# A change to a kernel

A Trainium2 kernel in raw Bass. Each change is traced through the code before it is run; then its result is given, and at the end why.

## The inputs

From the reference program:

~~~python
kernel_name = 'mk_decoder_preln_d1_seqx_r4_1f12a7'
~~~

The reference program's inputs, by name, type and shape:

~~~text
x: float32 [4, 1024, 256]
ctx_1024: float32 [4, 77, 256]
itok_BxS_1_4095: int32 [4, 1024]
L0_attn_in_proj_w: float32 [1024, 256]
L0_attn_conv_w: float32 [512, 1, 4]
L0_attn_x_proj_w: float32 [96, 512]
L0_attn_dt_proj_w: float32 [512, 64]
L0_attn_dt_proj_b: float32 [512]
L0_attn_A_log: float32 [512, 16]
L0_attn_D: float32 [512]
L0_attn_out_proj_w: float32 [256, 512]
L0_xattn_Wq: float32 [256, 256]
L0_xattn_bq: float32 [256]
L0_xattn_Wk: float32 [256, 256]
L0_xattn_bk: float32 [256]
L0_xattn_Wv: float32 [256, 256]
L0_xattn_bv: float32 [256]
L0_xattn_Wo: float32 [256, 256]
L0_xattn_bo: float32 [256]
L0_ffn_gate_w: float32 [8, 256]
L0_ffn_gate_up_w: float32 [8, 2048, 256]
L0_ffn_down_w: float32 [8, 256, 1024]
~~~

## The kernel

This version passes the check below. Parts that the changes do not touch are left out, as marked.

~~~python
import numpy as np
import concourse.bass as bass
from concourse import mybir
from collections import namedtuple
from contextlib import ExitStack
F32, BF16, I32, U32 = mybir.dt.float32, mybir.dt.bfloat16, mybir.dt.int32, mybir.dt.uint32
ACT = mybir.ActivationFunctionType
ALU = mybir.AluOpType
AXX = mybir.AxisListType.X
P = 128
BANK = 512
EPS = 1e-5
# ... lines 13 to 16 left out
STEPS = PAIRS + SINGLES
# ... lines 18 to 21 left out
NSLOTS = 8 * 4096 + 2 * P * 40
# ... lines 23 to 73 left out
def offsets():
    found, at = {}, 0
    for name, width in STATE_MAP:
        found[name] = at
        at += width
    for under, names in [*ATTENTION_MAP.items(), *EXPERTS_MAP.items()]:
        at_name = found[under]
        for name, width in names:
            found[name] = at_name
# ... lines 83 to 90 stand in the diff
PoolSteps = namedtuple("PoolSteps", "gather scatter rest")
Parts = namedtuple("Parts", "load_constants spread_values fills fill angle fill_out_act fill_out_dve keep_chunks pool_program act_program dve_program pe_program first last")
def mamba_phase(nc, place, ident, x, in_w, conv_w, xproj_w, dtproj_w, dtproj_b, a_log, d_vec, out_w, ident_c, c_rows_dram, x1, attention):
    NB, T, DM = x.shape
    ED, KC = conv_w.shape
    N = a_log.shape[1]
    R = dtproj_w.shape[0]
    KD = DM // P
    KE = ED // P
    CT = BANK
    TI = CT // P
    HALVES = T // CT
    NCH = NB * HALVES
    STEPS = N * KE
    TOTAL = NCH * STEPS
    ONE_ROW, C0, B0 = R, R + 32, R + 32 + N
    A_RING, BXT, HC = 6, 3, 4
# ... lines 108 to 115 left out
    with ExitStack() as ctx:
        def sem(name):
            return ctx.enter_context(nc.semaphore(name))
# ... lines 119 to 133 left out
        xnT = place("m_xnT", [P, KD, CT])
# ... lines 135 to 151 left out
        ps = ctx.enter_context(nc.psum_tensor("m_ps", [P, 8, BANK], F32))
        parts = attention(sem, ident, ps)
        Y, BX, J = 0, 4, 6
# ... lines 155 to 159 left out
        xt_done, in_done, z_done = sem("m_xt_done"), sem("m_in_done"), sem("m_z_done")
        yt_done, xp_done, bt_done = sem("m_yt_done"), sem("m_xp_done"), sem("m_bt_done")
        dt_done, ut_done, out_done = sem("m_dt_done"), sem("m_ut_done"), sem("m_out_done")
        emptied = [sem("m_emptied0"), sem("m_emptied1")]
# ... lines 164 to 170 left out
        scan_done, hc_done, y_done, carried = sem("m_scan_done"), sem("m_hc_done"), sem("m_y_done"), sem("m_carried")
        d_done, gated = sem("m_d_done"), sem("m_gated")
        N_CONST = 16 * 9
        LN = 2 * TI + 2
        bank_of = {"XT": (0, 1), "IN": (0, 1, 0, 1), "YT": (0, 0, 0, 0), "Z": (1, 0, 1, 0), "XP": (1,),
# ... lines 176 to 213 left out
        nth, fills = {}, [0, 0]
        for h in range(0, NCH + 1):
            for kind, i in order:
                c = h - 1 if kind in ("YT", "OUT") else h if kind == "KV" else h + 1
                if 0 <= c < NCH and (kind != "KV" or h == NCH - 1):
                    nth[kind, c, i] = fills[bank_of[kind][i]]
                    fills[bank_of[kind][i]] += 1
        first_bank = {"XT": (J, J + 1), "IN": (Y, Y + 1, Y + 2, Y + 3), "Z": (J, J + 1, Y + 2, Y + 3), "XP": (Y,),
                      "BT": (Y + 1,), "DT": (J, J + 1, BX, BX + 1), "UT": (Y, J, J + 1, Y + 1)}
        first_emptied = {kind: sem(f"m_first_{kind.lower()}") for kind in first_bank}
        def bank(kind, c, i=0):
            return ps[:, J + bank_of[kind][i] if c or kind not in first_bank else first_bank[kind][i], :]
        def wait_emptied(eng, kind, c, i=0):
            if c == 0 and kind in first_bank:
                eng.wait_ge(first_emptied[kind], i + 1)
            else:
                eng.wait_ge(emptied[bank_of[kind][i]], nth[kind, c, i] + 1)
        def empties(ins, kind, c, i=0):
            ins.then_inc(first_emptied[kind] if c == 0 and kind in first_bank else emptied[bank_of[kind][i]], 1)
        def rows_of_pool(row):
            return row // N * len(POOL_STATES) + sum(n < row % N for n in POOL_STATES)
        def wait_bxT(eng, row):
            eng.wait_ge(bxT_ready, TI * (row - rows_of_pool(row)))
            if rows_of_pool(row):
                eng.wait_ge(bxT_made, TI * rows_of_pool(row))
        def slots(body, attend):
            for h in range(-2, NCH + 1):
                for s in range(STEPS):
# ... lines 242 to 248 stand in the diff
        def _(sp):
            sp.dma_start(x_in[:], xv[0]).then_inc(x_loaded, 16)
            sp.dma_start(ident[:], ident_c).then_inc(w_in_loaded, 16)
# ... lines 252 to 263 left out
            def load_c(h, g):
# ... lines 265 to 267 left out
                sp.dma_start(c_bc[:, g * G:(g + 1) * G, :],
                             src.unsqueeze(0).to_broadcast([P, G, CT])).then_inc(cb_loaded[g], 16)
            for h in range(-1, NCH + 1):
                has_p, has_e = h + 1 < NCH, h - 1 >= 0
                if h + 2 < NCH:
                    sp.wait_ge(xt_done, KD * (h + 2))
                    sp.dma_start(x_in[:], xv[h + 2]).then_inc(x_loaded, 16)
                if h == NCH - 1:
                    sp.wait_ge(z_done, TI * NCH)
                    sp.wait_ge(ut_done, KE * NCH)
                    sp.wait_ge(dt_done, KE * NCH)
                    sp.wait_ge(a_ready, STEPS * (NCH - 1))
                    wait_bxT(sp, N * (NCH - 1))
                    sp.wait_ge(x1_stored, 16 * 2)
                    parts.load_constants(sp)
# ... lines 283 to 286 left out
                if h == NCH:
                    sp.wait_ge(hc_done, TOTAL // 2)
                    sp.wait_ge(d_done, KE * NCH)
                    wait_emptied(sp, "KV", NCH - 1, 2)
                    wait_emptied(sp, "KV", NCH - 1, 3)
                    parts.spread_values(sp)
                if has_p:
                    wait_emptied(sp, "XP", h + 1)
                    sp.dma_start(c_rows(h), xd_rows[C0:C0 + N, :]).then_inc(c_stored, 16)
                    sp.wait_ge(c_stored, 16 * (h + 2))
                    for g in range(NG - 1):
                        load_c(h, g)
# ... lines 299 to 304 left out
            sp.wait_ge(x1_stored, 16 * NCH)
            parts.keep_chunks(sp)
        @block.gpsimd
        def _(pool):
# ... lines 309 to 314 left out
            def tail_sums(c):
# ... lines 316 to 321 left out
                for k in range(1, TAIL):
# ... lines 323 to 327 left out
                    p.tensor_tensor(tail_sum[:, :, 0:some], tail_sum[:, :, 0:some], tail_tmp[:, :, 0:some],
                                    ALU.add).then_inc(tail_step, 1)
            def scale_u(k):
# ... lines 331 to 341 left out
                p.tensor_tensor(bxT[:, row % BXT, i, :], uT[c % 2][:, i, :],
                                bT[:, c % 2, i, n:n + 1].to_broadcast([P, ED]), ALU.mult).then_inc(bxT_made, 1)
            def pair(k):
# ... lines 345 to 348 left out
                pool.wait_ge(scan_done, s + 2)
# ... lines 350 to 353 left out
                p.tensor_tensor(hc_ring[:, k % HC, :, :], h_ring[:, n % 2, e:e + 2, :],
                                c_bc[:, n, :].unsqueeze(1).to_broadcast([P, 2, CT]), ALU.mult).then_inc(hc_done, 1)
            def normalise(c):
                pool.wait_ge(rstd_ready, c + 1)
                for i in range(TI):
                    p.tensor_scalar(x_in[:, i, :], x_in[:, i, :], nmean[:, i:i + 1], rstd[:, i:i + 1],
                                    ALU.add, ALU.mult).then_inc(xn_ready, 1)
# ... lines 361 to 371 left out
            def slot(h, s, at, has_p, has_s, has_e):
# ... lines 373 to 534 left out
        def _(dve):
# ... lines 536 to 553 left out
            def conv(c, e, k):
# ... lines 555 to 567 left out
                ins = v.scalar_tensor_tensor(out=xc[:, e, k:CT], in0=src[:, 0:CT - k], scalar=wconv[:, e, tap:tap + 1],
# ... lines 569 to 580 left out
            def spread(c):
# ... lines 582 to 584 left out
                v.tensor_scalar(rstd[:], mv[:, :, 1], EPS, None, ALU.add).then_inc(ln_step, 1)
# ... lines 586 to 615 left out
            def slot(h, s, at, has_p, has_s, has_e):
# ... lines 617 to 629 left out
                if has_e and s in GATE_AT:
                    dve.wait_ge(y_done, STEPS * h)
                    dve.wait_ge(z_silu, h)
                    for i in (0, 1) if s == GATE_AT[0] else (2, 3):
                        z = zT[(h - 1) % 2][:, i, :]
                        v.tensor_tensor(z, ps[:, Y + i, :], z, ALU.mult).then_inc(gated, 1)
                if has_p:
# ... lines 637 to 640 left out
                    for i in range(TI):
                        if s == Z_OUT_AT[i]:
                            if i == 0 and c >= 2:
                                dve.wait_ge(yt_done, KE * (c - 1))
# ... lines 645 to 650 left out
                if h == NCH - 1 and s in ANGLE_AT:
                    parts.angle(dve, ANGLE_AT.index(s))
                if h == NCH - 1:
                    for i in range(2, 4):
                        if s == KV_OUT_AT[i]:
                            wait_emptied(dve, "KV", h, i - 2)
                            empties(parts.fill_out_dve(dve, i, bank("KV", h, i)), "KV", h, i)
                if has_e:
                    for i in range(2):
                        if s == OUT_OUT_AT[i]:
                            dve.wait_ge(out_done, 2 * (h - 1) + i + 1)
                            dve.wait_ge(res_loaded, 16 * h)
# ... lines 663 to 669 stand in the diff
            def begin(kind, c, i=0):
                if (kind, c, i) in nth and nth[kind, c, i]:
                    pe.wait_ge(emptied[bank_of[kind][i]], nth[kind, c, i])
                return bank(kind, c, i)
            def turned(out, src, done):
                for i in range(TI):
                    last = t.transpose(out[:, i * P:(i + 1) * P], src(i), ident[:])
                last.then_inc(done, 1)
            def bx(k):
# ... lines 679 to 681 left out
                if k >= 2:
                    pe.wait_ge(scan_done, k - 1)
                turned(ps[:, BX + k % 2, :], lambda i: bxT[:, row % BXT, i, e * P:(e + 1) * P], bx_done)
            def y(k):
                c, n, e = k // STEPS, k % STEPS // KE, k % KE
                pe.wait_ge(hc_done, k // 2 + 1)
                for i in range(TI):
                    if n == 0 and e == 0 and c > 0:
                        pe.wait_ge(gated, TI * (c - 1) + i + 1)
                    last = t.matmul(ps[:, Y + i, e * P:(e + 1) * P], hc_ring[:, k // 2 % HC, e % 2, i * P:(i + 1) * P],
                                    ident[:], is_transpose=True, start=(n == 0 and e == 0), stop=(n == N - 1),
                                    skip_group_check=True)
                last.then_inc(y_done, 1)
            def d_term(c, e):
                if c == 0 and e == 0:
                    pe.wait_ge(diag_ready, KE)
                for i in range(TI):
                    last = t.matmul(ps[:, Y + i, e * P:(e + 1) * P], xc[:, e, i * P:(i + 1) * P], diag[:, e, :],
                                    start=False, stop=False, skip_group_check=True)
                last.then_inc(d_done, 1)
# ... lines 702 to 704 left out
            def project_x(c, e, k):
                if e == 0 and k == 0:
                    wait_emptied(pe, "XT", c, 0)
                    wait_emptied(pe, "XT", c, 1)
                out = begin("IN", c, e) if k == 0 else bank("IN", c, e)
                last = t.matmul(out, w_in[:, k, e * P:(e + 1) * P], xnT[:, k, :], start=(k == 0), stop=(k == KD - 1))
                if k == KD - 1:
                    last.then_inc(in_done, 1)
            def project_z(c, i, k):
                out = begin("Z", c, i) if k == 0 else bank("Z", c, i)
                last = t.matmul(out, xnT[:, k, i * P:(i + 1) * P], w_in[:, k, ED:2 * ED], start=(k == 0),
                                stop=(k == KD - 1))
                if k == KD - 1:
                    last.then_inc(z_done, 1)
            def project_xc(c, k):
# ... lines 720 to 725 left out
                last = t.matmul(bank("XP", c), w_x[:, k, :], xc[:, k, :], start=(k == 0), stop=(k == KE - 1))
                if k == KE - 1:
                    last.then_inc(xp_done, 1)
# ... lines 729 to 760 left out
            def slot(h, s, at, has_p, has_s, has_e):
# ... lines 762 to 814 left out
                if has_e:
                    for i in range(TI):
                        for k in range(KE):
                            if s == OUT_AT[i // 2] + 2 * (i % 2) + k // 2:
# ... lines 819 to 822 left out
                                last = t.matmul(bank("OUT", h - 1, i // 2)[:, i % 2 * DM:(i % 2 + 1) * DM],
                                                ygT[:, k, i * P:(i + 1) * P], w_out[:, k, :], start=(k == 0),
                                                stop=(k == KE - 1))
                                if i % 2 == 1 and k == KE - 1:
                                    last.then_inc(out_done, 1)
            pe.wait_ge(w_in_loaded, 32)
            turn = parts.pe_program(pe)
            def attend(g):
                if g == ATTEND_AT[0, 2][0]:
# ... lines 832 to 838 stand in the diff
            slots(slot, attend)
def attention_parts(nc, place, weights, sem, ident, ps, experts, x1, ctx_t, pos, wq, wk, wv, wo, bq, bk, bv, bo, head_mask_c, v_mask_c,
                    inv_freq_c, gate_w, rank_c, route_c, rec_c, blank_c, steps_c, x2, xn2, spare, slots, tables):
    NBR, T, DM = x1.shape
    M = ctx_t.shape[1] // NBR
    NH, HD, E = 16, 16, gate_w.shape[1]
    HP = NH // 2
    KD = DM // P
    CH = BANK
    TI = CH // P
    NC = NBR * T // CH
    CB = T // CH
    HM = HP // 2 * M
    SCALE = HD ** -0.5
    UNITS = v_mask_c.shape[1]
    ROWS = [min(P, HP * M - g * P) for g in range(UNITS)]
    TWO_PI = 2 * np.pi
# ... lines 856 to 858 left out
    ROUND = 1.5 * 2 ** 23
    PI_IN = 3.1415925
    CAP = NBR * T
    NT = NC * TI
    HT = 2 * TI
    TOTAL = HT * NC
    HALVES = 2 * NC
    FIRST = -2 * HT
    P_RING, T_RING = 3, 3
    START = -HT
# ... lines 869 to 871 left out
    X_RING = 5
    xa = [place(f"t_xa{n}", [P, TI, DM]) for n in range(X_RING)]
    wq_sb, wk_sb, wv_sb, wo_sb = (place(f"t_{n}", [P, KD, DM]) for n in ("wq", "wk", "wv", "wo"))
    bq_bc, bv_bc, bo_bc = (place(f"t_{n}", [P, DM]) for n in ("bq", "bv", "bo"))
    gw_sb, bk_col = place("t_gw", [P, KD, E]), place("t_bk", [P, KD])
    mask, inv_freq = place("t_mask", [P, HP]), place("t_inv_freq", [P, HD // 2])
    v_rows = place("t_v_rows", [P, NBR, DM])
    kT, ctx = place("t_kT", [P, KD, NBR * M]), place("t_ctx", [P, KD, NBR * M])
    k_blk, v_all = place("t_k_blk", [P, KD, NBR, HP * M]), place("t_v_all", [P, NBR, UNITS, DM])
    v_mask = place("t_v_mask", [P, UNITS, HP])
    pos_i, pos_f = place("t_pos_i", [P, NC * TI], I32), place("t_pos_f", [P, NC * TI])
    ang, turns, sin_t, cos_t, tmp_t = (place(f"t_trig{i}", [P, NC * TI, HD // 2]) for i in range(5))
# ... lines 884 to 887 left out
    xn, xnT = place("t_xn", [P, TI, DM]), place("t_xnT", [P, KD, CH])
    q_in, q_rot = place("t_q", [P, TI, DM]), place("t_q_rot", [P, TI, DM])
    rope_a, rope_b = place("t_rope_a", [P, TI, NH, HD // 2]), place("t_rope_b", [P, TI, NH, HD // 2])
# ... lines 891 to 907 left out
    eid, first = place("t_eid", [1, STEPS]), place("t_first", [1, STEPS])
    S_BANK, J_BANK, O_BANK, T_BANK = 0, 4, 5, 6
    angle_consts, k_consts, consts = sem("t_angle_consts"), sem("t_k_consts"), sem("t_consts")
    k_done, k_blocks = sem("t_k_done"), sem("t_k_blocks")
    v_done, v_masked = sem("t_v_done"), sem("t_v_masked")
    v_spread = [sem("t_v_spread0"), sem("t_v_spread1")]
    trig_step, sin_done = sem("t_trig_step"), sem("t_sin_done")
    x_loaded = sem("t_x_loaded")
    ln1, log1, rstd1_ready, xn_ready = sem("t_ln1"), sem("t_log1"), sem("t_rstd1_ready"), sem("t_xn_ready")
    ln2, log2, rstd2_ready, xn2_ready = sem("t_ln2"), sem("t_log2"), sem("t_rstd2_ready"), sem("t_xn2_ready")
# ... lines 918 to 924 stand in the diff
    tr_done, tr_evac, pv_done, o_evac = sem("t_tr_done"), sem("t_tr_evac"), sem("t_pv_done"), sem("t_o_evac")
    lg_kept, chosen, gap_ready, gap_exp = sem("t_lg_kept"), sem("t_chosen"), sem("t_gap_ready"), sem("t_gap_exp")
    rk_done, rstep, placed, scattered = sem("t_rk_done"), sem("t_rstep"), sem("t_placed"), [sem("t_scattered0"), sem("t_scattered1")]
# ... lines 928 to 931 left out
    for u in range(UNITS):
        filled = 0
        while filled < ROWS[u]:
            row = (u * P + filled) % M
            runs.append((u, filled, row, min(M - row, ROWS[u] - filled)))
            filled += runs[-1][-1]
    N_ANGLE, N_K, N_CONST = 16 * 2, 16 * (3 + KD), 16 * 12
    LN, ROPE = 2 * TI + 1, 6
    jobs_at = [[("XT", 0, 1), ("XT", 1, 1)], [("Q", 0, 1)], [("Q", 1, 1), ("NT", 0, -2)],
                [("NT", 1, -2), ("RK", 0, -3)], [("LG", 0, -2)], [], [("OUT", 0, -1), ("QT", 0, 1)],
                [("OUT", 1, -1), ("QT", 1, 1)]]
# ... lines 943 to 953 stand in the diff
        return c if (g - offset) % HT == 0 and 0 <= c < NC else None
    def units(g):
        half, at = g // TI, g % TI
        found = [(half - 2, 4)] if at == 0 else [(half - 1, 0), (half - 1, 1)] if at == 1 else [(half - 1, at)]
        return [(h, u) for h, u in found if 0 <= h < HALVES]
    def products(g):
        half, at = g // TI, g % TI
        found = [(half - 2, 3)] if at == 0 else [(half - 2, 4)] if at == 1 else \
            [(half - 1, 0), (half - 1, 1)] if at == 2 else [(half - 1, 2)]
        return [(h, u) for h, u in found if 0 <= h < HALVES]
# ... lines 964 to 967 left out
    def probs_of(g):
        return probs[:, g // TI % P_RING, g % TI, :].rearrange("p (h m) -> p h m", m=M)
    def scores_of(g):
        two = ps[:, S_BANK + 2 * (g % 2):S_BANK + 2 * (g % 2) + 2, 0:HM]
        return two.rearrange("p a (h m) -> p a h m", m=M)
    job_bank = ps[:, J_BANK, :]
# ... lines 974 to 976 left out
    def late_bank(kind, c, i=0):
        return ps[:, (J_BANK, T_BANK + 1)[LATE[kind, c, i][0]], :]
    def wait_late(eng, kind, c, i=0):
        b, n = LATE[kind, c, i]
        eng.wait_ge(late[b], n + 1)
    def late_emptied(ins, kind, c, i=0):
        ins.then_inc(late[LATE[kind, c, i][0]], 1)
# ... lines 984 to 987 left out
    def load_x(sp, c):
        if c:
            sp.wait_ge(x_loaded, 16 * c)
        sp.dma_start(xa[c % X_RING][:], x1c[c]).then_inc(x_loaded, 16)
    def load_constants(sp):
# ... lines 993 to 1007 left out
        sp.dma_start(slots.rearrange("(p j) d -> p (j d)", p=P), blank_c).then_inc(blanked, 16)
        load_x(sp, 1)
    def spread_values(sp):
# ... lines 1011 to 1013 left out
    def fills(i):
        return KD if i < KD else 2 * KD
    def fill(pe, i, j, bank):
        t = nc.tensor
        n = j % KD
        if i < KD:
            pe.wait_ge(k_consts, N_K)
            ins = t.matmul(bank[:, 0:NBR * M], wk_sb[:, n, i * P:(i + 1) * P], ctx[:, n, :], start=(n == 0), stop=(n == KD - 1))
            if j == fills(i) - 1:
                ins.then_inc(k_done, 1)
        else:
            pe.wait_ge(consts, N_CONST)
            half = j // KD
            b = 2 * (i - KD) + half
            ins = t.matmul(bank[0:M, half * DM:(half + 1) * DM], ctx[:, n, b * M:(b + 1) * M], wv_sb[:, n, :],
                           start=(n == 0), stop=(n == KD - 1))
            if j == fills(i) - 1:
                ins.then_inc(v_done, 1)
    def angle(dve, n):
# ... lines 1033 to 1038 left out
        if n == 0:
            ins = v.tensor_copy(pos_f[:], pos_i[:])
        if n == 1:
            ins = v.tensor_tensor(ang[:], pos_f[:].unsqueeze(2).to_broadcast(wide),
                                  inv_freq[:].unsqueeze(1).to_broadcast(wide), ALU.mult)
        if n == 2:
            ins = v.tensor_scalar(turns[:], ang[:], 1 / TWO_PI, ROUND, ALU.mult, ALU.add)
        if n == 3:
            ins = v.tensor_scalar(turns[:], turns[:], ROUND, None, ALU.subtract)
        if n in (4, 5, 6):
            ins = v.scalar_tensor_tensor(out=ang[:], in0=turns[:], scalar=-(C1, C2, C3)[n - 4], in1=ang[:],
                                         op0=ALU.mult, op1=ALU.add)
        if n == 7:
            ins = v.tensor_scalar(ang[:], ang[:], PI_IN, -PI_IN, ALU.min, ALU.max)
        if n == 8:
            ins = v.scalar_tensor_tensor(out=tmp_t[:], in0=ang[:], scalar=-1.0, in1=ang[:], op0=ALU.mult, op1=ALU.min)
        if n == 9:
            ins = v.tensor_scalar(tmp_t[:], tmp_t[:], np.pi / 2, None, ALU.add)
        ins.then_inc(trig_step, 1)
    def fill_out_act(act, c, bank):
        act.wait_ge(k_consts, N_K)
        act.wait_ge(k_done, c + 1)
        return nc.scalar.activation(kT[:, c, :], bank[:, 0:NBR * M], ACT.Identity, bias=bk_col[:, c:c + 1])
    def fill_out_dve(dve, i, bank):
        j = i - KD
        dve.wait_ge(consts, N_CONST)
        dve.wait_ge(v_done, j + 1)
        return nc.vector.tensor_tensor(v_rows[0:M, 2 * j:2 * j + 2, :],
                                       bank[0:M, :].rearrange("p (i d) -> p i d", d=DM),
                                       bv_bc[0:M, :].unsqueeze(1).to_broadcast([M, 2, DM]), ALU.add)
    def keep_chunks(sp):
        for c in range(2, X_RING):
            load_x(sp, c)
        sp.wait_ge(zeroed, 1)
        for rows in spare:
            sp.dma_start(rows, zero_rows[:]).then_inc(blanked, 16)
        def keep_x2(c):
            if c < NC - 1:
                wait_emptied(sp, "OUT", c, 1)
# ... lines 1078 to 1082 left out
            sp.dma_start(x2c[c], xa[c % X_RING][:]).then_inc(x2_stored, 16)
# ... lines 1084 to 1088 left out
        for c in range(NC - 2):
            keep_x2(c)
            keep_xn2(c)
            if c + X_RING < NC:
                sp.wait_ge(x2_stored, 16 * (c + 1))
                load_x(sp, c + X_RING)
        sp.wait_ge(tabled, 3)
        sp.wait_ge(qt_done, KD * NC)
# ... lines 1097 to 1104 left out
        sp.wait_ge(s_done, TOTAL)
# ... lines 1106 to 1112 left out
        sp.wait_ge(out_done, 2 * NC)
# ... lines 1114 to 1120 left out
        sp.wait_ge(x2_stored, 16 * NC)
        sp.wait_ge(xn2_kept, 16 * NC)
        sp.wait_ge(nt_done, KD * NC)
        weights.load_w1(sp, 3)
# ... lines 1125 to 1130 stand in the diff
            pool.wait_ge(v_spread[1 if b else 0], 16 * len(runs))
            n = ROWS[u]
            v = v_all[0:n, b, u, :].rearrange("p (a h d) -> p a h d", a=2, d=HD)
            tt(v, v, v_mask[0:n, u, :].unsqueeze(1).unsqueeze(3).to_broadcast([n, 2, HP, HD]),
               ALU.mult).then_inc(v_masked, 1)
        def mask_values(b):
            for u in range(UNITS):
                mask_value(b, u)
        def normalise(g):
# ... lines 1140 to 1150 stand in the diff
                wait_emptied(pool, "Q", c, 0)
            if k:
# ... lines 1153 to 1165 stand in the diff
                pool.wait_ge(placed, c + 1)
                if c == 0:
                    pool.wait_ge(blanked, 16 * 3)
            nc.gpsimd.indirect_dma_start(
                out=slots, out_offset=bass.IndirectOffsetOnAxis(ap=pos_u[:, c % 2, k, i:i + 1], axis=0),
                in_=rec[:, c * TI + i, k, :], in_offset=None).then_inc(scattered[c % 2], 16)
        steps_of = ex.pool(pool)
        def drain():
            normalise(TOTAL - 1)
            for n in range(TOTAL - SCATTER_AT - C5 * HT + HT, 2 * TI):
# ... lines 1176 to 1183 left out
            pool.wait_ge(placed, NC)
# ... lines 1185 to 1187 left out
            pool.wait_ge(x2_stored, 16 * NC)
            steps_of.rest(1)
        def slot(g):
            if g == TOTAL:
                return drain()
            c, q = g // HT, g % HT
            if g == START:
                nc.gpsimd.memset(zero_rows[:], 0.0).then_inc(zeroed, 1)
                pool.wait_ge(consts, N_CONST)
            if g == -2:
# ... lines 1198 to 1204 stand in the diff
            if 0 <= c < NC and q == 1:
                pool.wait_ge(xn_ready, TI * c + TI)
                tt(xa[c % X_RING][:], xa[c % X_RING][:], bo_bc[:].unsqueeze(1).to_broadcast([P, TI, DM]),
                   ALU.add).then_inc(bo_added, 1)
# ... lines 1209 to 1216 left out
            if g == TOTAL - 2:
# ... lines 1218 to 1220 left out
        return slot
    def act_program(act):
# ... lines 1223 to 1233 left out
        def exps(g):
            act.wait_ge(max_done, g + 1)
            half = g // TI
            if half >= P_RING and g % TI == 0:
                act.wait_ge(tr_done, UNITS * (half - P_RING) + UNITS)
            src, dst = scores_of(g), probs_of(g)
            for h in range(HP):
                last = a.activation(dst[:, h, :], src[:, h // (HP // 2), h % (HP // 2), :], ACT.Exp,
                                    bias=nmax[:, g % 2, h:h + 1])
            last.then_inc(exp_done, 1)
        def turned(h, u):
            k, n = UNITS * h + u, ROWS[u]
            act.wait_ge(tr_done, k + 1)
            if k >= T_RING:
                act.wait_ge(pv_done, k - T_RING + 1)
            a.activation(pT[0:n, k % T_RING, :], ps[0:n, T_BANK + k % 2, :], ACT.Copy).then_inc(tr_evac, 1)
        def head_out(h):
# ... lines 1251 to 1253 left out
            a.activation(oT[:, h // 2 % 2, h % 2, :], ps[:, O_BANK, :], ACT.Copy).then_inc(o_evac, 1)
        def angle_tables():
            act.wait_ge(trig_step, 8)
            a.activation(sin_t[:], ang[:], ACT.Sin).then_inc(sin_done, 1)
            act.wait_ge(trig_step, 10)
            a.activation(cos_t[:], tmp_t[:], ACT.Sin).then_inc(sin_done, 1)
# ... lines 1260 to 1274 left out
        def drain():
# ... lines 1276 to 1286 left out
            turned(L, 4)
# ... lines 1288 to 1305 left out
                steps_of.gate_up(1, g)
            steps_of.rest(2)
        def slot(g):
# ... lines 1309 to 1315 stand in the diff
            if 0 <= g < TOTAL:
                exps(g)
            for h, u in units(g):
                turned(h, u)
            for kind, k, i in jobs(g):
                if kind == "XT":
# ... lines 1322 to 1328 stand in the diff
                        act.wait_ge(s_done, HT * (k - 2) + HT)
                    a.activation(qT[:, k % 2, i, :], job_bank, ACT.Copy, scale=SCALE).then_inc(emptied, 1)
                if kind == "NT":
# ... lines 1332 to 1334 left out
                    a.activation(xn2T[:, i, :], job_bank, ACT.Copy).then_inc(emptied, 1)
# ... lines 1336 to 1338 left out
            if q == 0 and 0 <= c - 2 < NC:
                root(rstd2, ln2, log2, c - 2, rstd2_ready)
            if q == 1 and 0 <= c - 2 < NC:
                normed(c - 2)
            if q == 6 and 0 <= c + 2 < NC:
                root(rstd1, ln1, log1, c + 2, rstd1_ready)
# ... lines 1345 to 1356 stand in the diff
            for i in range(TI):
                dve.wait_ge(chain, LN * c + i + 1)
                v.bn_aggr(mv[:, i, :], st[:, i, :]).then_inc(chain, 1)
            dve.wait_ge(chain, LN * c + 2 * TI)
            v.tensor_scalar(rstd[:], mv[:, :, 1], EPS, None, ALU.add).then_inc(chain, 1)
        def apply(c, out, mv, rstd, rstd_ready, ready):
            dve.wait_ge(rstd_ready, c + 1)
            for i in range(TI):
                v.tensor_scalar(out[:, i, :], xa[c % X_RING][:, i, :], mv[:, i, 0:1], rstd[:, i:i + 1],
                                ALU.subtract, ALU.mult).then_inc(ready, 1)
# ... lines 1367 to 1384 left out
        def then(ins):
            done[0] += 1
            ins.then_inc(rstep, 1)
            dve.wait_ge(rstep, done[0])
        index, index_past, index_cap = (route[:, k * E:(k + 1) * E] for k in range(3))
# ... lines 1390 to 1396 left out
        def choose(c, part):
# ... lines 1398 to 1414 left out
            if part == 3:
                then(v.tensor_tensor(both[:], one[:, 0, :, :], one[:, 1, :, :], ALU.add))
                v.tensor_tensor_scan(upto[:].rearrange("p e i -> p (e i)"), segment,
                                     both[:].rearrange("p e i -> p (e i)"), 0.0, ALU.mult, ALU.add).then_inc(chosen, 1)
                v.tensor_tensor(gap[:, c % 2, :], best[:, 1, :], best[:, 0, :], ALU.subtract).then_inc(gap_ready, 1)
# ... lines 1420 to 1428 left out
        def place(c):
# ... lines 1430 to 1435 left out
            if c <= C5:
                v.sem_inc(emptied, 1)
# ... lines 1438 to 1454 left out
        def table(lo, hi):
            v.tensor_copy(tables[:, 0, lo:hi], eid[:, lo:hi]).then_inc(tabled, 1)
            v.tensor_copy(tables[:, 1, lo:hi], first[:, lo:hi]).then_inc(tabled, 1)
            v.tensor_scalar(tables[:, 2, lo:hi], eid[:, lo:hi], 16.0, 16.0, ALU.mult, ALU.add).then_inc(tabled, 1)
# ... lines 1459 to 1522 left out
        def projected(c, i):
            dve.wait_ge(out_done, 2 * c + i + 1)
            dve.wait_ge(bo_added, c + 1)
            x = xa[c % X_RING][:, 2 * i:2 * i + 2, :]
            late_emptied(v.tensor_tensor(x, late_bank("OUT", c, i).rearrange("p (i d) -> p i d", d=DM), x, ALU.add),
                         "OUT", c, i)
# ... lines 1529 to 1568 left out
        def slot(g):
            if g == TOTAL:
                return drain()
            c, q = g // HT, g % HT
            if g == START:
                dve.wait_ge(consts, N_CONST)
            if 0 <= g - 1 < TOTAL - 2:
                recip(g - 1)
            if 0 <= g + 1 < TOTAL:
                maxima(g + 1)
            if g >= TOTAL - 2:
                recip(g)
            for kind, k, i in jobs(g):
                if kind == "Q":
# ... lines 1583 to 1590 stand in the diff
                    x = xa[k % X_RING][:, 2 * i:2 * i + 2, :]
                    v.tensor_tensor(x, job_bank.rearrange("p (i d) -> p i d", d=DM), x, ALU.add).then_inc(emptied, 1)
                if kind == "LG":
# ... lines 1594 to 1601 stand in the diff
                if q == 3:
                    dve.wait_ge(x_loaded, 16 * (c + 3))
                if q in (3, 4):
# ... lines 1605 to 1608 left out
                if q == 7:
                    if c + 2:
                        dve.wait_ge(xt_done, KD * (c + 2))
                    apply(c + 2, xn, mv1, rstd1, rstd1_ready, xn_ready)
            if q == 7 and 0 <= c - 1 < NC:
# ... lines 1614 to 1622 left out
            if q == 0 and 0 <= c - 2 < NC:
                shift(c - 2, nmr2, mv2, rstd2, rstd2_ready, nmr2_ready)
        return slot
    def pe_program(pe):
        t = nc.tensor
        def turned(src, done, bank=job_bank):
            for i in range(TI):
                last = t.transpose(bank[:, i * P:(i + 1) * P], src(i), ident[:])
            last.then_inc(done, 1)
        def projected(i, src, w, done, bank=job_bank):
            for n in range(2):
                tile = 2 * i + n
                for m in range(KD):
                    last = t.matmul(bank[:, n * DM:(n + 1) * DM], src(m)[:, tile * P:(tile + 1) * P],
                                    w[:, m, :], start=(m == 0), stop=(m == KD - 1))
            last.then_inc(done, 1)
        def logits(bank):
            for j in range(TI):
                for m in range(KD):
                    last = t.matmul(bank[:, j * E:(j + 1) * E], xn2T[:, m, j * P:(j + 1) * P], gw_sb[:, m, :],
                                    start=(m == 0), stop=(m == KD - 1))
            last.then_inc(lg_done, 1)
        def ranks(c):
            pe.wait_ge(chosen, c + 1)
            bank, flat = rank_bank(c), upto[:].rearrange("p e i -> p (e i)")
            t.matmul(bank[:, 0:E * TI], rank_w[:, 1, :], flat, start=True, stop=False)
            t.matmul(bank[:, 0:E * TI], rank_w[:, 0, :], both[:].rearrange("p e i -> p (e i)"),
                     start=False, stop=True)
# ... lines 1651 to 1665 stand in the diff
                pe.wait_ge(o_evac, 2 * c + 2)
                projected(i, lambda m: oT[:, c % 2, m, :], wo_sb, out_done)
            if kind == "NT":
                pe.wait_ge(xn2_ready, TI * c + TI)
                turned(lambda j: xn2s[:, c % 2, j, i * P:(i + 1) * P], nt_done)
            if kind == "LG":
                wait_emptied(pe, "NT", c, 1)
                logits(job_bank)
            if kind == "RK":
                ranks(c)
        def scores(g):
# ... lines 1677 to 1681 left out
            for n in range(2):
                last = t.matmul(ps[:, S_BANK + 2 * (g % 2) + n, 0:HM], qT[:, c % 2, hf, i * P:(i + 1) * P],
                                k_blk[:, hf, c // CB, n * HM:(n + 1) * HM], start=True, stop=True)
            last.then_inc(s_done, 1)
        def turn(h, u):
            k, n = UNITS * h + u, ROWS[u]
            if u == 0:
                pe.wait_ge(norm_done, TI * h + TI)
            if k >= 2:
                pe.wait_ge(tr_evac, k - 1)
            for i in range(TI):
                last = t.transpose(ps[0:n, T_BANK + k % 2, i * P:(i + 1) * P],
                                   probs[:, h % P_RING, i, u * P:u * P + n], ident[:])
            last.then_inc(tr_done, 1)
# ... lines 1696 to 1706 left out
        def late_job(kind, c, i=0):
# ... lines 1708 to 1727 left out
        def drain():
# ... lines 1729 to 1738 left out
            pe.wait_ge(emptied, nth["RK", C5, 0])
# ... lines 1740 to 1764 left out
            for g in range(1, 4):
                steps_of.gate_up(1, g)
            steps_of.rest(2)
# ... lines 1768 to 1775 stand in the diff
                turn(h, u)
            todo = jobs(g)
            ahead = 1 if g < TOTAL else 0
            for kind, c, i in todo[:ahead]:
                job(kind, c, i)
            for h, u in products(g):
                times_v(h, u)
            for kind, c, i in todo[ahead:]:
                job(kind, c, i)
        return slot
    return Parts(load_constants, spread_values, fills, fill, angle, fill_out_act, fill_out_dve, keep_chunks, pool_program, act_program, dve_program, pe_program, FIRST, TOTAL + 1)
def tiles_of(s):
    return (2 * s, 2 * s + 1) if s < PAIRS else (PAIRS + s,)
def expert_weights(place, sem, tables, slots, gate_up_w, down_w):
    E, D, F2 = gate_up_w.shape
    KD, KF = D // P, F2 // 2 // P
    NSLOT = slots.shape[0]
# ... lines 1793 to 1807 left out
    def load_meta(sp, s):
        row = sp.value_load(tables[0:1, 1, s:s + 1], min_val=0, max_val=NSLOT - 2 * P)
        n, lo = len(tiles_of(s)), tiles_of(s)[0]
# ... lines 1811 to 1813 left out
def experts_parts(nc, place, sem, ident, weights, xn2, tables, out, ps, gu_at, y_at, x_at, tabled, exp_done, o_evac, late_j,
# ... lines 1815 to 1817 left out
    _, E, KF, D = w2.shape
    F = KF * P
    KD = D // P
    X_RING = 4
# ... lines 1822 to 1833 left out
    x_loaded = [sem(f"e_x_loaded{i}") for i in range(X_RING)]
# ... lines 1835 to 1859 left out
    def pool_program(pool):
        def gather(s):
            if s >= X_RING:
                pool.wait_ge(x_turned, s - X_RING + 1)
            pool.wait_ge(meta_loaded[s % M_RING], 16 * (s // M_RING + 1))
            lo, n = tiles_of(s)[0], len(tiles_of(s))
            nc.gpsimd.tensor_copy(who[:, lo:lo + n], meta[:, lo:lo + n, 0]).then_inc(who_ready, 1)
# ... lines 1867 to 1885 left out
    def act_program(act):
# ... lines 1887 to 1905 left out
    def dve_program(dve):
        def gate_up(s, g):
            k = first_group[s] + g
            dve.wait_ge(g_ready, k + 1)
            if s >= 2 and g == 0:
                dve.wait_ge(y_done, s - 1)
            n = chunks_of[s]
            nc.vector.tensor_tensor(h_out(s, g), gact[:, k % 2, :].rearrange("p (f t) -> p f t", f=n),
                                    gu_bank(s, g, 1).rearrange("p (f t) -> p f t", f=n),
                                    ALU.mult).then_inc(h_ready, 1)
        def down(s):
            dve.wait_ge(y_done, s + 1)
            if s >= 2:
                dve.wait_ge(added, 16 * (tiles_of(s - 2)[-1] + 1))
            for i, tile in enumerate(tiles_of(s)):
                last = nc.vector.tensor_scalar(y[:, s % 2, i, :], y_bank(s)[:, i * D:(i + 1) * D],
                                               meta[:, tile, 1:2], None, ALU.mult)
            last.then_inc(y_ready, 1)
        def rest(begin):
            for s in range(begin, STEPS):
                gate_up(s, 0)
                down(s - 1)
                for g in range(1, groups_of[s]):
                    gate_up(s, g)
            down(STEPS - 1)
        return Steps(None, gate_up, down, rest)
    def pe_program(pe):
        t = nc.tensor
        def turn_x(s):
# ... lines 1935 to 1942 left out
            for c in range(KD):
                for i in range(n):
                    last = t.transpose(x_bank(s)[:, (c * n + i) * P:(c * n + i + 1) * P],
# ... lines 1946 to 1994 left out
def decoder_layer(nc, a, out):
    NB, T, DM = a["x"].shape
# ... lines 1997 to 2001 left out
    x1 = nc.dram_tensor("x1", (NB, T, DM), F32).ap()
    xn2 = nc.dram_tensor("xn2", (NTOK + P, DM), F32).ap()
    slots = nc.dram_tensor("slots", (NSLOTS, 2), F32).ap()
    x2 = out[0:NTOK, :].rearrange("(b t) d -> b t d", b=NB)
    with ExitStack() as ctx:
        tables = ctx.enter_context(nc.sbuf_tensor("tables", [1, 3, STEPS], I32))
        start = -(-nc.sbuf_base // 32) * 32
        ctx.enter_context(nc.sbuf_tensor("arena", [P, ARENA], F32))
        def place(name, shape, dt=F32):
            return nc.alloc_sbuf_tensor_at(name, shape, dt, offset=start + 4 * MAP[name])
        def sem(name):
            return ctx.enter_context(nc.semaphore(name))
# ... lines 2014 to 2024 left out
def kernel(**inputs):
# ... lines 2026 to 2028 left out
    B, T, D = i["x"].shape
    ED, _, KC = i["L0_attn_conv_w"].shape
    N = i["L0_attn_A_log"].shape[1]
    E = i["L0_ffn_gate_w"].shape[0]
    HD = 16
# ... lines 2034 to 2038 left out
    M = i["ctx_1024"].shape[1]
# ... lines 2040 to 2069 left out
~~~

## The check

Each version is built for the chip and then run in the instruction-level simulator with its race detector on. The run must end, and the outputs must be finite and agree with the reference within bounds. A version can fail by a data race, a semaphore race, a deadlock, NaN or inf, wrong values, a read of memory that it has not written, or a refusal by the build. The simulator fills memory that was never written with NaN and refuses most reads of bytes that still belong to an earlier tile.

## Change 1, to the kernel above

~~~diff
--- before.py
+++ after.py
@@ -83,8 +83,9 @@
             at_name += width
     return found, at
 MAP, ARENA = offsets()
-ATTEND_AT = {(-1, 50): range(-16, -10), (-1, 60): (-10,), (0, 0): (-9,), (0, 2): (-8,), (0, 21): (-7,), (0, 22): (-6,),
-             (0, 23): (-5,), (0, 24): (-4,), (0, 51): (-3,), (0, 53): (-2,), (0, 55): (-1,)}
+ATTEND_AT = {(-1, 50): range(-16, -10), (-1, 60): (-10,), (0, 0): (-9,), (0, 2): (-8,), (0, 20): (-7, -6), (0, 23): (-5,),
+             (0, 24): (-4,), (0, 51): (-3, -2), (0, 52): (-1,), (0, 54): (0,), (0, 56): (1,)}
+FIRST_LEFT = 1 + max(g for found in ATTEND_AT.values() for g in found)
 Weights = namedtuple("Weights", "w1 w2 meta w1_loaded w2_loaded meta_loaded load_w1 load_w2 load_meta")
 Experts = namedtuple("Experts", "sp pool act dve pe")
 Steps = namedtuple("Steps", "turn_x gate_up down rest")
@@ -242,7 +243,7 @@
                     body(h, s, STEPS * h + s, 0 < h + 1 < NCH, 0 <= h < NCH, h - 1 >= 0)
                     for g in ATTEND_AT.get((h - NCH, s), ()):
                         attend(g)
-            for g in range(0, parts.last):
+            for g in range(FIRST_LEFT, parts.last):
                 attend(g)
         block = ctx.enter_context(nc.Block())
         @block.sync
@@ -663,7 +664,12 @@
                             r = x_res[:, 2 * i:2 * i + 2, :]
                             empties(v.tensor_tensor(r, bank("OUT", h - 1, i).rearrange("p (i d) -> p i d", d=DM), r,
                                                     ALU.add), "OUT", h - 1, i)
-            slots(slot, parts.dve_program(dve))
+            turn = parts.dve_program(dve)
+            def attend(g):
+                if g == ATTEND_AT[0, 2][0]:
+                    dve.wait_ge(scan_done, TOTAL)
+                turn(g)
+            slots(slot, attend)
         @block.tensor
         def _(pe):
             t = nc.tensor
@@ -832,7 +838,7 @@
                     pe.wait_ge(scan_done, TOTAL)
                 if g == -1:
                     pe.wait_ge(gated, TI * NCH)
-                if g == 0:
+                if g == FIRST_LEFT:
                     for n in range(2):
                         pe.wait_ge(emptied[n], fills[n])
                 turn(g)
@@ -918,7 +924,8 @@
     nmr2_ready = sem("t_nmr2_ready")
     xt_done, q_done, qt_done = sem("t_xt_done"), sem("t_q_done"), sem("t_qt_done")
     out_done, nt_done, lg_done = sem("t_out_done"), sem("t_nt_done"), sem("t_lg_done")
-    emptied = sem("t_emptied")
+    emptied, o_emptied = sem("t_emptied"), sem("t_o_emptied")
+    rope_first = sem("t_rope_first")
     rope_step, bo_added = sem("t_rope_step"), sem("t_bo_added")
     s_done, max_done, exp_done = sem("t_s_done"), sem("t_max_done"), sem("t_exp_done")
     sum_done, recip_done, norm_done = sem("t_sum_done"), sem("t_recip_done"), sem("t_norm_done")
@@ -943,11 +950,19 @@
     CHOOSE_AT, SHARE_AT, PLACE_AT, GAP_AT, SCATTER_AT = (22, 22, 24, 24), 26, 27, 25, 28
     def jobs(g):
         return [(kind, g // HT + ahead, i) for kind, i, ahead in jobs_at[g % HT] if 0 <= g // HT + ahead < NC]
-    nth = {job: n for n, job in enumerate(job for g in range(FIRST, TOTAL) for job in jobs(g))}
+    IN_O = (("XT", 0, 1), ("Q", 0, 1))
+    nth = {job: n for n, job in enumerate(job for g in range(FIRST, TOTAL) for job in jobs(g) if job not in IN_O)}
     C5, C6, C7 = NC - 3, NC - 2, NC - 1
     nth["RK", C5, 0] = len(nth)
     def wait_emptied(eng, kind, c, i=0):
-        eng.wait_ge(emptied, nth[kind, c, i] + 1)
+        if (kind, c, i) in IN_O:
+            eng.wait_ge(o_emptied, IN_O.index((kind, c, i)) + 1)
+        else:
+            eng.wait_ge(emptied, nth[kind, c, i] + 1)
+    def empties(ins, kind, c, i=0):
+        ins.then_inc(o_emptied if (kind, c, i) in IN_O else emptied, 1)
+    def bank_of(kind, c, i=0):
+        return ps[:, O_BANK if (kind, c, i) in IN_O else J_BANK, :]
     ROPE_AT = (3, 3, 4, 4, 5, 5)
     def chunk_at(g, offset):
         c = (g - offset) // HT
@@ -1125,6 +1140,16 @@
         for s in range(M_AHEAD, EARLY):
             weights.load_meta(sp, s)
         ex.sp(sp)
+    def turn_by(eng, c, k, lo, hi):
+        def half(t, n):
+            return t[:, lo:hi, :].rearrange("p i (h d) -> p i h d", d=HD)[:, :, :, n * HD // 2:(n + 1) * HD // 2]
+        def table(t):
+            return t[:, c * TI + lo:c * TI + hi, :].unsqueeze(2).to_broadcast([P, hi - lo, NH, HD // 2])
+        ra, rb = rope_a[:, lo:hi, :, :], rope_b[:, lo:hi, :, :]
+        out, in0, in1, op = ((ra, half(q_in, 0), table(cos_t), ALU.mult), (rb, half(q_in, 1), table(sin_t), ALU.mult),
+                             (half(q_rot, 0), ra, rb, ALU.subtract), (ra, half(q_in, 1), table(cos_t), ALU.mult),
+                             (rb, half(q_in, 0), table(sin_t), ALU.mult), (half(q_rot, 1), ra, rb, ALU.add))[k]
+        return eng.tensor_tensor(out, in0, in1, op)
     def pool_program(pool):
         tt = nc.gpsimd.tensor_tensor
         def mask_value(b, u):
@@ -1140,11 +1165,7 @@
             pool.wait_ge(recip_done, g + 1)
             tt(probs_of(g), probs_of(g), rtotal[:, g % 2, :].unsqueeze(2).to_broadcast([P, HP, M]),
                ALU.mult).then_inc(norm_done, 1)
-        def half(t, n):
-            return t[:].rearrange("p i (h d) -> p i h d", d=HD)[:, :, :, n * HD // 2:(n + 1) * HD // 2]
-        def rope(c, k):
-            def table(t):
-                return t[:, c * TI:(c + 1) * TI, :].unsqueeze(2).to_broadcast([P, TI, NH, HD // 2])
+        def rope(c, k, lo=0, hi=TI):
             if k == 0:
                 pool.wait_ge(sin_done, 2)
                 wait_emptied(pool, "Q", c, 1)
@@ -1153,13 +1174,7 @@
                 pool.wait_ge(rope_step, ROPE * c + k)
             if k == 2 and c:
                 pool.wait_ge(qt_done, KD * c)
-            ins = (lambda: tt(rope_a[:], half(q_in, 0), table(cos_t), ALU.mult),
-                   lambda: tt(rope_b[:], half(q_in, 1), table(sin_t), ALU.mult),
-                   lambda: tt(half(q_rot, 0), rope_a[:], rope_b[:], ALU.subtract),
-                   lambda: tt(rope_a[:], half(q_in, 1), table(cos_t), ALU.mult),
-                   lambda: tt(rope_b[:], half(q_in, 0), table(sin_t), ALU.mult),
-                   lambda: tt(half(q_rot, 1), rope_a[:], rope_b[:], ALU.add))[k]()
-            ins.then_inc(rope_step, 1)
+            turn_by(nc.gpsimd, c, k, lo, hi).then_inc(rope_step, 1)
         def scatter(c, n):
             k, i = n // TI, n % TI
             if n == 0 and c <= C5:
@@ -1198,7 +1213,10 @@
                 mask_values(0)
             if 0 <= g - 1 < TOTAL:
                 normalise(g - 1)
-            if 0 <= c + 1 < NC:
+            if g == START + 2:
+                for k in range(ROPE):
+                    rope(0, k, 2, TI)
+            if 0 < c + 1 < NC:
                 for k in range(ROPE):
                     if q == ROPE_AT[k]:
                         rope(c + 1, k)
@@ -1309,7 +1327,7 @@
             if g == TOTAL:
                 return drain()
             c, q = g // HT, g % HT
-            if g == START + 1:
+            if g == START - 1:
                 angle_tables()
             if g % TI == 2 and 0 <= g // TI - 2 < HALVES:
                 head_out(g // TI - 2)
@@ -1322,7 +1340,7 @@
                     act.wait_ge(xt_done, KD * k + i + 1)
                     if i == 0 and k:
                         act.wait_ge(q_done, 2 * k)
-                    a.activation(xnT[:, i, :], job_bank, ACT.Copy).then_inc(emptied, 1)
+                    empties(a.activation(xnT[:, i, :], bank_of(kind, k, i), ACT.Copy), kind, k, i)
                 if kind == "QT":
                     act.wait_ge(qt_done, KD * k + i + 1)
                     if k >= 2:
@@ -1345,12 +1363,11 @@
         return slot
     def dve_program(dve):
         v = nc.vector
-        def key_blocks():
+        def key_blocks(c):
             dve.wait_ge(k_consts, N_K)
-            for c in range(KD):
-                for h in range(HP):
-                    v.tensor_scalar(k_blk[:, c, :, h * M:(h + 1) * M], kT[:, c, :].rearrange("p (b m) -> p b m", m=M),
-                                    mask[:, h:h + 1], None, ALU.mult).then_inc(k_blocks, 1)
+            for h in range(HP):
+                v.tensor_scalar(k_blk[:, c, :, h * M:(h + 1) * M], kT[:, c, :].rearrange("p (b m) -> p b m", m=M),
+                                mask[:, h:h + 1], None, ALU.mult).then_inc(k_blocks, 1)
         def measure(c, i, st, chain):
             v.bn_stats(st[:, i, :], xa[c % X_RING][:, i, :]).then_inc(chain, 1)
         def spread(c, st, mv, rstd, chain):
@@ -1583,8 +1600,14 @@
                     dve.wait_ge(q_done, 2 * k + i + 1)
                     if k:
                         dve.wait_ge(rope_step, ROPE * k)
-                    v.tensor_tensor(q_in[:, 2 * i:2 * i + 2, :], job_bank.rearrange("p (i d) -> p i d", d=DM),
-                                    bq_bc[:].unsqueeze(1).to_broadcast([P, 2, DM]), ALU.add).then_inc(emptied, 1)
+                    empties(v.tensor_tensor(q_in[:, 2 * i:2 * i + 2, :], bank_of(kind, k, i).rearrange("p (i d) -> p i d", d=DM),
+                                            bq_bc[:].unsqueeze(1).to_broadcast([P, 2, DM]), ALU.add), kind, k, i)
+                    if k == 0 and i == 1:
+                        dve.wait_ge(sin_done, 2)
+                        for n in range(ROPE):
+                            if n:
+                                dve.wait_ge(rope_first, n)
+                            turn_by(v, 0, n, 0, 2).then_inc(rope_first, 1)
                 if kind == "OUT":
                     dve.wait_ge(out_done, 2 * k + i + 1)
                     dve.wait_ge(bo_added, k + 1)
@@ -1594,8 +1617,10 @@
                     dve.wait_ge(lg_done, k + 1)
                     v.tensor_copy(lg[:].rearrange("p e i -> p i e"),
                                   job_bank[:, 0:TI * E].rearrange("p (i e) -> p i e", e=E)).then_inc(emptied, 1)
+            if g == START:
+                key_blocks(0)
             if g == START + 3:
-                key_blocks()
+                key_blocks(1)
             if g in LIST_AT:
                 list_early(LIST_AT.index(g))
             if 0 <= c + 2 < NC:
@@ -1651,15 +1676,18 @@
             t.matmul(bank[:, E * TI:E * TI + E], rank_w[:, 1, :], upto[:, :, TI - 1],
                      start=True, stop=True).then_inc(rk_done, 1)
         def job(kind, c, i):
-            if nth[kind, c, i]:
+            if nth.get((kind, c, i)):
                 pe.wait_ge(emptied, nth[kind, c, i])
             if kind == "XT":
                 pe.wait_ge(xn_ready, TI * c + TI)
-                turned(lambda j: xn[:, j, i * P:(i + 1) * P], xt_done)
+                turned(lambda j: xn[:, j, i * P:(i + 1) * P], xt_done, bank_of(kind, c, i))
             if kind == "Q":
+                wait_emptied(pe, "XT", c, 0)
                 wait_emptied(pe, "XT", c, 1)
-                projected(i, lambda m: xnT[:, m, :], wq_sb, q_done)
+                projected(i, lambda m: xnT[:, m, :], wq_sb, q_done, bank_of(kind, c, i))
             if kind == "QT":
+                if c == 0:
+                    pe.wait_ge(rope_first, ROPE)
                 pe.wait_ge(rope_step, ROPE * c + ROPE)
                 turned(lambda j: q_rot[:, j, i * P:(i + 1) * P], qt_done)
             if kind == "OUT":
@@ -1768,8 +1796,8 @@
         def slot(g):
             if g == TOTAL:
                 return drain()
-            if g == -1:
-                pe.wait_ge(k_blocks, KD * HP)
+            if g in (-1, TI - 1):
+                pe.wait_ge(k_blocks, HP * (g // TI + 2))
             if 0 <= g + 1 < TOTAL:
                 scores(g + 1)
             for h, u in units(g):
~~~

### Trace

1. Hunks in order.
 - `ATTEND_AT` moves attention slots -7..1 to earlier mamba slots. `FIRST_LEFT` becomes 2, and the tail loop starts there.
 - DVE gets an `attend` that waits `scan_done` TOTAL at g=-8.
 - PE waits `emptied[n]` against `fills[n]` at g=2 instead of g=0.
 - New semaphores are `o_emptied` and `rope_first`.
 - `IN_O` jobs (XT 0 0 and Q 0 0) leave `nth` and use O_BANK (5) with `o_emptied`.
 - `turn_by` is the shared rope step. Pool does tiles 2..3 of chunk 0 at g=-6, and DVE does tiles 0..1 right after Q 0 1.
 - `angle_tables` moves from -7 to -9.
 - `key_blocks` splits: c=0 at -8 and c=1 at -5.
 - `job` uses `nth.get`, and Q waits both XT parts. QT of chunk 0 also waits `rope_first`.
 - The PE wait on `k_blocks` is split between g=-1 and g=3.

2. Numbers. TI=4, HT=8, and KD=2. `jobs(g)` gives g=-8: XT 0 0, XT 0 1; g=-7: Q 0 0; g=-6: Q 0 1; g=-2: QT 0 0; g=-1: QT 0 1; g=0: XT 1 0, XT 1 1; g=1: Q 1 0. FIRST_LEFT = 1+1 = 2, and ATTEND_AT covers -16..1 once each, so no slot is lost or repeated.

3. Does the count on `emptied` survive? With IN_O removed, nth is XT01=0, Q01=1, QT00=2, QT01=3, XT10=4. ACT's XT 0 0 and DVE's Q 0 0 go through `empties` to `o_emptied`, so exactly two increments leave `emptied` and every later index falls by two. The `RK` entry is `len(nth)` and shifts with them. The counts agree.

4. Bank 5. XT 0 0 writes it after PE's `scan_done` TOTAL at g=-8, when the BX banks are done. Q 0 0 waits `wait_emptied(pe, "XT", c, 0)`, which is o_emptied ≥ 1. The first product into O_BANK is at g=6, in `products(6)`: (0,0),(0,1). PE has by then waited `rope_step` 6, and pool issued those steps after `wait_emptied(pool, "Q", c, 0)`, which is o_emptied ≥ 2. Bank 5 is therefore empty. The value 1 can come only from ACT, because DVE's increment needs PE's Q 0 0, which follows it.

5. Banks 6 and 7 with the wait moved to g=2. Could g=0 or 1 touch T_BANK? `units(0)` gives (-2,4) and `units(1)` gives (-1,0),(-1,1), all dropped. The first is `units(5)`. Scores 1 and 2 use banks 2,3 and 0,1, guarded by `gated` at g=-1, and jobs use bank 4. The move holds.

6. Input of later chunks. DVE waits x_loaded 48 at g=3, which is still in the tail, after the slots that move. At g=1 pool adds `bo_bc` to xa[0] after `xn_ready` 4, from the apply at g=-9. No unmet wait is pulled into the mamba slots here.

7. `key_blocks(0)` at g=-8 reads kT[:,0], written by ACT in `fill_out_act`. DVE's earlier `wait_emptied(dve, "KV", h, i - 2)` for i=2,3 waits for KV 0 and 1, so both kT halves are complete. PE waits HP*(−1+2)=8 at g=-1 before scores(0), and HP*(0+2)=16 at g=3 before scores(4), the first with hf=1. This closes. The arena overlay that k_blk, sin_t and q_rot lie under is in left-out lines.

8. `angle_tables` at -9 waits trig_step 8 and 10, produced by DVE in h=NCH-1. `sin_done` then reaches 2 with no dependence on later slots, so no cycle arises.

9. DVE at g=-6. It waits q_done ≥ 2, writes q_in[:,2:4] from Q 0 1, waits sin_done ≥ 2, then issues `turn_by(v, 0, 0, 0, 2)`. That reads q_in[:,0:2], written by Q 0 0 on the same DVE at g=-7. Steps n=1..5 have `dve.wait_ge(rope_first, n)`. What orders n=0 after the Q 0 0 write? The write increments `o_emptied` to 2, and no printed DVE line waits on it.

10. Could another wait imply it? q_done=2 comes from PE's Q 0 1. `nth.get` gives 1, so PE waits emptied ≥ 1 (XT 0 1), then o_emptied ≥ 1 (XT 0 0) and emptied ≥ 1. None of these includes Q 0 0's evacuation. In the earlier version Q 0 1 shared bank 4 and waited emptied ≥ 3, which did include it; moving Q 0 0 to bank 5 removed that chain. sin_done comes from ACT at -9 and implies nothing either. Slots -7 and -6 now both run at (0,20), so no mamba work lies between, and the printed slot has no measure or apply at q=1 or 2. `list_early` depends on LIST_AT, which is left out.

11. Is program order on DVE enough? The Trainium skill on the vector engine says the DRAIN does not make a same-engine read-after-write safe, and that a semaphore or one intervening DVE op removes the stale read. The Q 0 1 evacuation is one such op, so silicon values may be right. The check runs a race detector, though, and the kernel's own `spread` waits `chain` for each bn_stats even with other ops between. A detector that goes by semaphore order has nothing ordering the write of q_in[:,0:2] before the read.

12. The pool half. k=0 waits sin_done 2, Q 0 1 and Q 0 0, and its tiles 2..3 are disjoint from DVE's 0..1 in q_in, rope_a and q_rot. Later k wait rope_step k, and six increments are made once. Chunk 1's pool rope reuses rope_a[:,0:2] after Q 1 evacuations, which follow PE's `rope_first` 6 through q_done. Both halves of q_rot are waited for by QT 0. This side is ordered.

13. Deadlock at (0,20): pool waits DVE, DVE waits PE's Q 0 1, and PE waits ACT's XT evacuations from (0,2). Each dependence points to an equal or earlier slot without a cycle. The operands are fp32 SBUF with three free dims, which is legal.

14. Weighing. Counts, banks and slot order close. The one open access is DVE's first rope read of q_in[:,0:2] after its own Q 0 0 write, whose former semaphore path went with the bank move. It would exist on every schedule. The forecast is a data race report, with doubt because an instruction lies between the two and some lines are unseen.

Verdict before the run: it fails with a data race (chance of passing: 42 in 100).

### Result

The version failed with a data race.

~~~text
RaceCondition: Single-core race (core 0)
READ(t_q_130) without proper synchronization with prior op WRITE(t_q_130) which is DVE instruction #906, but this READ is only synchronized with DVE instructions through #893.
Prior Instruction I-10936 : DVE TensorTensor wait:S[t_q_done]>=1 out=[dt.float32@t_q_130_set:[[1024, 128], [1, 512]]] in=[dt.float32@m_ps_set+2048:[[4096, 128], [1, 512]], dt.float32@t_bq_101_set:[[256, 128], [0, 2], [1, 256]]] op=AluOpType.add  update:S[t_emptied]++1
Current Instruction I-10940 : DVE TensorTensor wait:S[t_sin_done]>=2 out=[dt.float32@t_rope_a_132_set:[[512, 128], [1, 256]]] in=[dt.float32@t_q_130_set:[[1024, 128], [16, 32], [1, 8]], dt.float32@t_trig3_119_set:[[256, 128], [8, 2], [0, 16], [1, 8]]] op=AluOpType.mult  update:S[t_rope_first]++1
~~~

## Trying a fix

Steps 9 and 10 found this: #906 (I-10936) evacuates Q 0 0, and I-10940 is rope step 0, covered through #893. But `m_ps_set+2048` is bank 4 and the update `t_emptied`: `IN_O` holds part 1. The count that this write raises is therefore `emptied` ≥ 2, not `o_emptied`, and the read can wait for it.

~~~diff
--- before.py
+++ after.py
@@ -1605,4 +1605,5 @@
                     if k == 0 and i == 1:
                         dve.wait_ge(sin_done, 2)
+                        wait_emptied(dve, "Q", 0, 0)
                         for n in range(ROPE):
                             if n:
~~~

With XT 0 0 at index 0 and Q 0 0 at index 1, the new wait asks for 2, both increments issued before it. The third, QT 0 0, follows PE's wait for `rope_first` 6, so neither a deadlock nor a semaphore race arises. Later steps inherit the order, and Pool reads only tiles 2..3, already waited for. The remaining risk is a hidden fault in the unseen arena overlays, since slots 0 and 1 now run earlier. Chance of passing: 82 in 100.

The patched version passed the check.

The run confirms that ordering the first rope read after the Q 0 0 evacuation clears the report, and that no overlay fault showed; the try's doubt about overlays rested on left-out lines. The patched version was not run on a chip. One wait cures the fault by supplying the missing order. It gives up no part of the change, and the printed Pool half already waits for both Q parts.

## Why change 1 failed

The deciding rule, from the message and the vector engine page of the Trainium skill, is that DVE program order is not completion. The change adds rope step 0 on DVE, which reads the q_in tiles 0..1 that the Q 0 0 evacuation wrote, and no wait of DVE covers that write. In the old bank PE's wait for `emptied` >= 3 ahead of Q 0 1 would have covered it through `q_done` >= 2; the move of Q 0 1 to bank 5 took that wait away. On a chip (not run) the Q part 1 evacuation lies between. That page measured one intervening DVE op as enough to remove a stale read, so likely only the checker objects.

The trace in hindsight. The forecast was right. Steps 9 to 11 decided it, though `IN_O`, which is compared with (kind, c, i), was misread.
Step 1: "XT 0 0 and Q 0 0"; the entries are XT 0 1 and Q 0 1. Also "moves attention slots -7..1 to earlier mamba slots"; slots -5, -4 and -3 keep their places.
Step 3: "XT01=0, Q01=1"; it is XT00=0, Q00=1, and the ACT and DVE evacuations named there increment `emptied`.
Step 4: "XT 0 0 writes it"; XT 0 1 does. The wait on XT part 0, "which is o_emptied ≥ 1", is `emptied` >= 1; the wait on XT part 1 is `o_emptied` >= 1. Pool's wait on Q 0 0 is `emptied` >= 2; its wait on Q 0 1 is `o_emptied` >= 2. DVE's increment of `o_emptied` follows PE's Q 0 1, not Q 0 0.
Step 9: "increments `o_emptied` to 2"; it raises `emptied` to 2.
Step 10: "`nth.get` gives 1"; it gives None. `emptied` >= 1 stands for XT 0 0 and `o_emptied` >= 1 for XT 0 1. "moving Q 0 0 to bank 5 removed that chain"; Q 0 1 moved.
Step 14: "whose former semaphore path"; the DVE rope read is new in this change, so it had no former path. What went is the path that the old bank's wait would have given it.
The result settles step 11's doubt about program order for the checker, not for silicon. Step 7's overlay and step 10's `LIST_AT` rested on left-out lines.

To carry over. For every read that a change adds, find the semaphore wait or the explicit drain that covers the write before it, even where the same engine made that write. When a job moves to another PSUM bank or counter, check which accesses, on any engine, need the order that the old wait gave. Read the job tuple's field order from the code that builds it.
